# A change to a kernel

A Trainium2 kernel in raw Bass. Each change is traced through the code before it is run; then its result is given, and at the end why.

## The inputs

From the reference program:

~~~python
kernel_name = 'mk_prb_d1_jaxref_r8_16d3a0'
~~~

The reference program's inputs, by name, type and shape:

~~~text
L0_attn_u: float32 [16, 512, 128]
L0_attn_dt: float32 [64]
L0_attn_A: float32 [64]
L0_attn_Bmat: float32 [128, 64]
L0_attn_C: float32 [64, 128]
L0_attn_D: float32 [128]
L0_attn_norm_w: float32 [128]
L0_ffn_wqkv: float32 [2, 128, 1536]
L0_ffn_q_scale: float32 [2, 64]
L0_ffn_k_scale: float32 [2, 64]
L0_ffn_wo: float32 [2, 512, 128]
L0_ffn_ln_g: float32 [2, 128]
L0_ffn_ln_b: float32 [2, 128]
L0_ffn_w1: float32 [2, 128, 682]
L0_ffn_b1: float32 [2, 682]
L0_ffn_w2: float32 [2, 341, 128]
L0_ffn_b2: float32 [2, 128]
~~~

## The kernel

This version passes the check below. Parts that the changes do not touch are left out, as marked.

~~~python
from contextlib import ExitStack
import numpy as np
import concourse.bass as bass
from concourse import mybir
F32 = mybir.dt.float32
F32R = mybir.dt.float32r
BF16 = mybir.dt.bfloat16
ALU = mybir.AluOpType
ACT = mybir.ActivationFunctionType
AX = mybir.AxisListType
P = 128
NB = 16
SEQ = 512
D = 128
TILES = SEQ // P
HEADS = 8
PAIRS = HEADS // 2
DH = 64
WIN = 64
INNER = HEADS * DH
HID = D * 4 * 2 // 3
LAYERS = 2
S = 64
HB = 3
# ... lines 25 to 27 left out
MASKED = -1e30
STEPS = LAYERS * NB
# ... lines 30 to 44 left out
def masks():
# ... lines 46 to 49 left out
    own, before, none = k <= q, k >= q, np.zeros((WIN, WIN), bool)
# ... lines 51 to 53 left out
    add = lambda m: np.where(m, np.float32(0), np.float32(MASKED)).astype(np.float32)
# ... lines 55 to 61 left out
def wait(eng, sem, value):
    if not (isinstance(value, int) and value <= 0):
        eng.wait_ge(sem, value)
# ... lines 65 to 69 left out
        def sb(name, shape, dt=F32):
            return ctx.enter_context(nc.sbuf_tensor(name, shape, dt))
        w = {
            "ident": sb("ident", [P, P]),
            "ident_b": sb("ident_b", [P, P], BF16),
# ... lines 75 to 84 left out
            "wo": sb("wo", [P, LAYERS, PAIRS, D]),
# ... lines 86 to 94 left out
def first_pass(nc, ctx, i, u_tok, acc_tok, w):
    def sb(name, shape, dt=F32):
        return ctx.enter_context(nc.sbuf_tensor(name, shape, dt))
    def pb(name, shape, dt=F32):
        return ctx.enter_context(nc.psum_tensor(name, shape, dt))
# ... lines 100 to 123 left out
    mv = sb("mv", [P, 2, TILES, 2])
# ... lines 125 to 178 left out
    def _(sp):
        sp.dma_start(u[:, 0], u_tok[0]).then_inc(u_in[0], 16)
        for dst, src in early:
            sp.dma_start(dst, src).then_inc(early_in, 16)
        sp.dma_start(u[:, 1], u_tok[1]).then_inc(u_in[1], 16)
        for dst, src in late:
            sp.dma_start(dst, src).then_inc(late_in, 16)
        with sp.Fori(1, NB // 2) as p:
            for half in range(2):
                sp.wait_ge(acc_ready, 2 * p + (half - 1))
                sp.dma_start(u[:, half], u_tok[2 * p + half]).then_inc(u_in[half], 16)
# ... lines 190 to 203 left out
    def _(dve):
# ... lines 205 to 210 left out
        nc.vector.tensor_scalar(b_mat[:, :], b_raw[:, :], norm_w[:, 0:1], None, ALU.mult).then_inc(b_ready, 1)
# ... lines 212 to 232 left out
        def step(b, half, p):
# ... lines 234 to 243 left out
            nc.vector.tensor_scalar(var_eps[:, half], mv[:, half, :, 1], 1e-5, None, ALU.add).then_inc(u_var, 1)
            dve.wait_ge(u_rstd, b + 1)
            wait(dve, xn_turned, b - 1)
            wait(dve, un_ready, b - 1)
# ... lines 248 to 252 left out
            nc.vector.tensor_scalar(sums_eps[:, half], sums[:, half], 1.0 / D, 1e-6, ALU.mult, ALU.add).then_inc(sums_var, 1)
            dve.wait_ge(driven, b + 1)
            wait(dve, y_done, b - 1)
            nc.vector.tensor_tensor_scan(states[:, half], decay[:, :], drive[:, half], 0.0,
                                         ALU.mult, ALU.add).then_inc(scanned, 1)
            dve.wait_ge(y_done, b + 1)
            wait(dve, acc_out[half], 16 * p)
            nc.vector.tensor_tensor(acc[:, half].rearrange("p t d -> p (t d)"), p_y[half][:, :],
                                    u[:, half].rearrange("p t d -> p (t d)"), ALU.add).then_inc(acc_ready, 1)
        pairs(dve, step)
        dve.wait_ge(late_in, 16 * len(late))
        nc.vector.tensor_copy(w["ident_b"][:, :], w["ident"][:, :])
# ... lines 265 to 267 left out
        for l in range(LAYERS):
# ... lines 269 to 273 left out
            nc.vector.tensor_scalar(w1_scaled[:, l], w1_raw[:, l], ln_g[:, l:l + 1], None, ALU.mult).then_inc(w1_ready, 1)
# ... lines 275 to 287 left out
    def _(act):
# ... lines 289 to 292 left out
        def step(b, half, p):
            act.wait_ge(xn_ready, b + 1)
            wait(act, sums_var, b - 1)
# ... lines 296 to 303 left out
            nc.scalar.copy(w["xT"][:, bass.ds(b * SEQ, SEQ)], p_x[half][:, :]).then_inc(x_copied, 1)
            act.wait_ge(rms_ready, b + 1)
            wait(act, un_turned, b - 1)
# ... lines 307 to 310 left out
            nc.scalar.copy(unT[:, half], p_u[half][:, :]).then_inc(un_copied, 1)
# ... lines 312 to 317 left out
        for half in range(2):
            act.wait_ge(acc_out[half], 16 * (NB // 2))
        act.wait_ge(late_in, 16 * len(late))
        for l in range(LAYERS):
            nc.scalar.copy(w["wqkv_hi"][:, l], wqkv_raw[:, l]).then_inc(hi_split, 1)
            act.wait_ge(w1_ready, l + 1)
            nc.scalar.copy(w["w1_hi"][:, l], w1_scaled[:, l]).then_inc(hi_split, 1)
    @block.tensor
    def _(pe):
# ... lines 327 to 329 left out
        def step(b, half, p):
            pe.wait_ge(xn_ready, b + 1)
            wait(pe, x_copied, b - 1)
            for t in range(TILES):
                last = nc.tensor.transpose(p_x[half][:, t * P:(t + 1) * P], xn[:, half, t], w["ident"][:, :])
# ... lines 335 to 337 left out
                last = nc.tensor.transpose(p_u[half][:, t * P:(t + 1) * P], un[:, half, t], w["ident"][:, :])
# ... lines 339 to 342 left out
            wait(pe, acc_ready, b - 1)
# ... lines 344 to 351 left out
        pe.wait_ge(x_copied, NB)
# ... lines 353 to 359 left out
def layer_steps(nc, ctx, acc_tok, out_tok, w):
    def sb(name, shape, dt=F32):
        return ctx.enter_context(nc.sbuf_tensor(name, shape, dt))
    def pb(name, shape, dt=F32):
        return ctx.enter_context(nc.psum_tensor(name, shape, dt))
    def sem(name):
        return ctx.enter_context(nc.semaphore(name))
    xT = w["xT"]
    h_hi = sb("h_hi", [P, SEQ], F32R)
    h_lo = sb("h_lo", [P, SEQ], F32R)
# ... lines 370 to 376 stand in the diff
    qT = sb("qT", [P, PAIRS, P])
    qT_hi = sb("qT_hi", [P, PAIRS, P], F32R)
    kT = sb("kT", [P, PAIRS, WIN + SEQ])
    kT_hi = sb("kT_hi", [P, PAIRS, WIN + SEQ], F32R)
    v_own = sb("v_own", [P, TILES, HEADS, DH + 1])
    v_mix = sb("v_mix", [P, TILES, HEADS, DH + 1])
    mx = sb("mx", [P, 2, PAIRS])
    mx_b = sb("mx_b", [P, 2, 2 * PAIRS], BF16)
    mxT = sb("mxT", [2 * HEADS, P], BF16)
    probs = [sb(f"probs{g}", [P, PAIRS, 2, WIN]) for g in range(2)]
    rden = sb("rden", [P, 2, PAIRS])
    o_tok = sb("o_tok", [P, PAIRS, 2, DH])
    oT = sb("oT", [P, PAIRS, SEQ])
    x1 = sb("x1", [P, SEQ])
    h2 = sb("h2", [P, SEQ + 1])
    stats = sb("stats_f", [P, TILES, 6])
    spare = sb("spare_f", [P, 1])
    mv = sb("mv_f", [P, TILES, 2])
    var_eps = sb("var_eps_f", [P, TILES])
    rs = sb("rs", [P, TILES])
    h2_tok = sb("h2_tok", [P, TILES, P])
    hn = sb("hn", [P, TILES, P])
    hn_hi = sb("hn_hi", [P, SEQ], F32R)
    hn_lo = sb("hn_lo", [P, SEQ], F32R)
    gate = sb("gate", [HM, HB, SEQ])
    gated = sb("gated", [HM, HB, SEQ])
    x2 = sb("x2", [P, SEQ])
    acc = sb("acc", [P, SEQ])
    result = sb("result", [P, SEQ])
# ... lines 406 to 414 stand in the diff
    zeroed = sem("zeroed")
    h_hi_ready, h_lo_ready = sem("h_hi_ready"), sem("h_lo_ready")
    qk_done, v_done, sq_done, v_copied = sem("qk_done"), sem("v_done"), sem("sq_done"), sem("v_copied")
    rot_done, ss_sum, ss_ready, rn_ready = sem("rot_done"), sem("ss_sum"), sem("ss_ready"), sem("rn_ready")
    added, qkn_ready, q_turned, k_turned = sem("added"), sem("qkn_ready"), sem("q_turned"), sem("k_turned")
    qT_ready, q_hi_ready, kT_ready = sem("qT_ready"), sem("q_hi_ready"), sem("kT_ready")
    v_mixed = [sem(f"v_mixed{t}") for t in range(TILES)]
    s_done, max_done, mx_hi, mx_ready = sem("s_done"), sem("max_done"), sem("mx_hi"), sem("mx_ready")
    mx_turned, mxT_ready, st_done, p_ready = sem("mx_turned"), sem("mxT_ready"), sem("st_done"), sem("p_ready")
    pv_done, den_ready, o_ready, o_turned, oT_ready = sem("pv_done"), sem("den_ready"), sem("o_ready"), sem("o_turned"), sem("oT_ready")
    wo_done, x1_ready, h2_ready, h2_turned, h2_copied = sem("wo_done"), sem("x1_ready"), sem("h2_ready"), sem("h2_turned"), sem("h2_copied")
    stat_done, mv_done, var_ready, rs_ready = sem("stat_done"), sem("mv_done"), sem("var_ready"), sem("rs_ready")
    hn_ready, hn_turned, hn_hi_ready, hn_lo_ready = sem("hn_ready"), sem("hn_turned"), sem("hn_hi_ready"), sem("hn_lo_ready")
    gate_done, up_done, gelu_ready, gated_ready = sem("gate_done"), sem("up_done"), sem("gelu_ready"), sem("gated_ready")
    w2_done, x2_ready, x2_turned, ffn_done = sem("w2_done"), sem("x2_ready"), sem("x2_turned"), sem("ffn_done")
    acc_in, result_ready, out_stored = sem("acc_in"), sem("result_ready"), sem("out_stored")
    def run(eng, step):
        step(0, 0, None, None)
        step(1, 0, 0, None)
        with eng.Fori(2, NB) as s:
            step(s, 0, 0, 0)
        step(NB, 1, 0, 0)
        step(NB + 1, 1, 1, 0)
        with eng.Fori(NB + 2, STEPS) as s:
            step(s, 1, 1, 1)
        step(STEPS, None, 1, 1)
        step(STEPS + 1, None, None, 1)
# ... lines 442 to 449 stand in the diff
        def step(s, layer, before, tail):
            for t, n, new, scored, weighed, begun, ended in slots(s, layer, before, tail):
                if new:
# ... lines 453 to 460 stand in the diff
        sp.dma_start(acc[:, :].rearrange("p (t d) -> p t d", t=TILES), acc_tok[0]).then_inc(acc_in, 16)
        run(sp, step)
    @block.gpsimd
    def _(pool):
        def step(s, layer, before, tail):
            for t, n, new, scored, weighed, begun, ended in slots(s, layer, before, tail):
                if new:
                    pool.wait_ge(ss_ready, n + 1)
# ... lines 469 to 483 stand in the diff
    @block.scalar
# ... lines 485 to 496 stand in the diff
            nc.scalar.activation(gate[0:r, j], p_v[0:r, :], ACT.Gelu,
                                 bias=w["b1"][0:r, layer, HB + j:HB + j + 1]).then_inc(gelu_ready, 1)
        def exp(m, g):
            act.wait_ge(st_done, 2 * m + g + 1)
            wait(act, pv_done, 2 * m + g - 1)
            nc.scalar.activation(probs[g][:, :, :, :].rearrange("p j w q -> p (j w q)"),
# ... lines 503 to 549 stand in the diff
        act.wait_ge(zeroed, 8)
        split_rounded(0)
        run(act, step)
        act.wait_ge(out_stored, 16 * NB)
    @block.vector
    def _(dve):
        def split_rest(s):
            at = (s % NB) * SEQ
            dve.wait_ge(h_hi_ready, s + 1)
            nc.vector.tensor_tensor(h_lo[0:WIN, :], xT[0:WIN, bass.ds(at, SEQ)], h_hi[0:WIN, :].bitcast(F32), ALU.subtract)
            nc.vector.tensor_tensor(h_lo[WIN:P, 1:SEQ], xT[WIN:P, bass.ds(at, SEQ - 1)],
                                    h_hi[WIN:P, 1:SEQ].bitcast(F32), ALU.subtract).then_inc(h_lo_ready, 1)
        def weighed_mean(m, g):
            dve.wait_ge(pv_done, 2 * m + g + 1)
            nc.vector.reciprocal(rden[:, g, :], p_oh[:, :, DH]).then_inc(den_ready, 1)
            dve.wait_ge(den_ready, 2 * m + g + 1)
# ... lines 566 to 575 stand in the diff
            q_k = p_qk[:, :, :].rearrange("p a (h d) -> p a h d", h=HEADS)
            return nc.vector.tensor_tensor(rot_b[:, :, :, nc_half], q_k[:, :, :, other],
                                           w["sin"][:, layer, t, :, nc_half].unsqueeze(2).to_broadcast([P, 2, HEADS, 32]), ALU.mult)
        def cosine_part(layer, t):
            return nc.vector.tensor_tensor(rot_a[:, :, :, :], p_qk[:, :, :].rearrange("p a (h d) -> p a h d", h=HEADS),
                                           w["cos"][:, layer, t].unsqueeze(2).to_broadcast([P, 2, HEADS, DH]), ALU.mult)
        def gated_values(k, layer, j):
            r = HROWS[j]
            dve.wait_ge(up_done, HB * (k - 1) + j + 1)
            dve.wait_ge(gelu_ready, HB * (k - 1) + j + 1)
            nc.vector.scalar_tensor_tensor(gated[0:r, j], p_t[0:r, :], w["b1"][0:r, layer, j:j + 1], gate[0:r, j],
# ... lines 587 to 654 stand in the diff
                    last.then_inc(stat_done, 1)
                    dve.wait_ge(stat_done, s)
                    nc.vector.memset(spare[:, :], 0.0)
                    for c in range(TILES):
                        last = nc.vector.bn_aggr(mv[:, c], stats[:, c])
# ... lines 660 to 666 stand in the diff
                                                       ALU.add, ALU.add).then_inc(ffn_done, 1)
                    else:
                        b = s - NB - 2
                        nc.vector.scalar_tensor_tensor(x2[:, :], p_v[:, :], w["b2"][:, 1:2], x1[:, :],
                                                       ALU.add, ALU.add).then_inc(x2_ready, 1)
# ... lines 672 to 679 stand in the diff
        nc.vector.memset(v_mix[:, :, :, DH:DH + 1], 1.0).then_inc(zeroed, 1)
        nc.vector.memset(v_mix[WIN:P, 0, :, 0:DH], 0.0).then_inc(zeroed, 1)
        nc.vector.memset(h_hi[WIN:P, 0:1].bitcast(F32), 0.0).then_inc(zeroed, 1)
        nc.vector.memset(h_lo[WIN:P, 0:1].bitcast(F32), 0.0).then_inc(zeroed, 1)
        nc.vector.memset(h2[WIN:P, 0:1], 0.0).then_inc(zeroed, 1)
        split_rest(0)
        run(dve, step)
    @block.tensor
    def _(pe):
        def project(s, layer, t, n, parts):
            tok = slice(P * t, P * (t + 1))
            for part in parts:
                dst = [p_qk[:, 0, :], p_qk[:, 1, :], p_v[:, :]][part]
                cols = slice(INNER * part, INNER * (part + 1))
                nc.tensor.matmul(dst, h_hi[:, tok], w["wqkv_lo"][:, layer, cols], start=True, stop=False)
                nc.tensor.matmul(dst, h_lo[:, tok], w["wqkv_hi"][:, layer, cols], start=False, stop=False)
                last = nc.tensor.matmul(dst, h_hi[:, tok], w["wqkv_hi"][:, layer, cols], start=False, stop=True)
            return last
        def project_qk(s, layer, t, n):
            if t == 0:
                pe.wait_ge(h_hi_ready, s + 1)
# ... lines 701 to 750 stand in the diff
                pe.wait_ge(mxT_ready, m + 1)
            dst = p_st[g]
            nc.tensor.matmul(dst, w["ident_b"][:, :], w["k_mask"][:, min(u, 1), :].unsqueeze(1).to_broadcast([P, PAIRS, P]),
                             start=True, stop=False, skip_group_check=True)
            for j in range(PAIRS):
                nc.tensor.matmul(dst[:, j, :], w["sel"][:, 2 * j + g, :], mxT[:, :], start=False, stop=False, skip_group_check=True)
            even, before, odd = WIN + P * u, P * u, 2 * WIN + P * u
            for j in range(PAIRS):
                nc.tensor.matmul(dst[0:WIN, j, :], kT[rows, j, even:even + WIN], qT[rows, j, :],
                                 start=False, stop=True, skip_group_check=True)
                nc.tensor.matmul(dst[WIN:P, j, 0:WIN], kT[rows, j, before:before + WIN], qT[rows, j, 0:WIN],
                                 start=False, stop=True, skip_group_check=True)
                last = nc.tensor.matmul(dst[WIN:P, j, WIN:P], kT[rows, j, odd:odd + WIN], qT[rows, j, WIN:P],
                                        start=False, stop=True, skip_group_check=True)
# ... lines 765 to 771 stand in the diff
                for win, v in ((0, v_mix), (1, v_own)):
                    last = nc.tensor.matmul(p_oh[WIN * win:WIN * (win + 1), j, :], probs[g][:, j, win, :], v[:, u, 2 * j + g, :],
                                            start=True, stop=True, skip_group_check=True)
            last.then_inc(pv_done, 1)
        def hidden(k, layer, j, a):
            r = HROWS[j]
            dst, done = (p_v, gate_done) if a else (p_t, up_done)
            at = a * HID + HM * j
            cols = slice(at, at + r)
            nc.tensor.matmul(dst[0:r, :], w["w1_lo"][:, layer, cols], hn_hi[:, :], start=True, stop=False)
            nc.tensor.matmul(dst[0:r, :], w["w1_hi"][:, layer, cols], hn_lo[:, :], start=False, stop=False)
            nc.tensor.matmul(dst[0:r, :], w["w1_hi"][:, layer, cols], hn_hi[:, :], start=False, stop=True).then_inc(done, 1)
        def turn(dst, src, done):
# ... lines 785 to 881 stand in the diff
           "k_scale": "L0_ffn_k_scale", "wo": "L0_ffn_wo", "ln_g": "L0_ffn_ln_g", "ln_b": "L0_ffn_ln_b",
           "w1": "L0_ffn_w1", "b1": "L0_ffn_b1", "w2": "L0_ffn_w2", "b2": "L0_ffn_b2"}
def kernel(**inputs):
    import concourse.bacc as bacc
    from concourse.bass_utils import run_bass_kernel_spmd
    nc = bacc.Bacc("TRN2", target_bir_lowering=False, num_devices=1)
    rot_cos, rot_sin = rotary_tables()
    q_mask, k_mask = masks()
    arrays = {name: np.ascontiguousarray(inputs[full]) for name, full in _INPUTS.items()}
# ... lines 891 to 898 left out
~~~

## The check

Each version is built for the chip and then run in the instruction-level simulator with its race detector on. The run must end, and the outputs must be finite and agree with the reference within bounds. A version can fail by a data race, a semaphore race, a deadlock, NaN or inf, wrong values, a read of memory that it has not written, or a refusal by the build. The simulator fills memory that was never written with NaN and refuses most reads of bytes that still belong to an earlier tile.

## Change 1, to the kernel above

~~~diff
--- before.py
+++ after.py
@@ -370,7 +370,7 @@
     sq = sb("sq", [P, 2 * HEADS, DH])
     rot_a = sb("rot_a", [P, 2, HEADS, DH])
     rot_b = sb("rot_b", [P, 2, HEADS, DH])
-    qk_n = sb("qk_n", [P, 2 * HEADS, DH])
+    qk_n = sb("qk_n", [P, 2, 2 * HEADS, DH])
     ss = sb("ss", [P, 2 * HEADS])
     ss_clip = sb("ss_clip", [P, 2 * HEADS])
     rn = sb("rn", [P, 2 * HEADS])
@@ -406,9 +406,9 @@
     p_qk = pb("p_qk", [P, 2, INNER])
     p_v = pb("p_v", [P, 512])
     p_t = pb("p_t", [P, 512])
-    p_s = pb("p_s", [P, 2, 512])
-    p_st6 = pb("p_st6", [P, PAIRS, P])
-    p_st = [p_st6[:, :, :], p_s[:, 1, :].rearrange("p (j q) -> p j q", j=PAIRS)]
+    p_bank = {bank: pb(f"p_bank{bank}", [P, 512])[:, :] for bank in (4, 5, 6)}
+    p_query = [p_bank[bank][:, 0:2 * (P + WIN)] for bank in (4, 5, 6, 4)]
+    p_st = [p_bank[bank].rearrange("p (j q) -> p j q", j=PAIRS) for bank in (6, 5)]
     p_o = pb("p_o", [P, 512])
     p_oh = p_o[:, 0:PAIRS * (DH + 1)].rearrange("p (j d) -> p j d", j=PAIRS)
     p_mx = p_o[0:2 * HEADS, 384:448].bitcast(BF16)
@@ -442,8 +442,8 @@
     def slots(s, layer, before, tail):
         new, old = layer is not None, before is not None
         for t in range(TILES):
-            yield (t, 4 * s + t, new, (new if t >= 1 else old), (new if t >= 2 else old),
-                   old and t >= 2, tail is not None and t < 2)
+            yield (t, 4 * s + t, new, (new if t >= 2 else old), (new if t >= 3 else old),
+                   old and t == 3, tail is not None and t < 3)
     block = ctx.enter_context(nc.Block())
     @block.sync
     def _(sp):
@@ -453,8 +453,9 @@
                     sp.wait_ge(v_copied, n + 1)
                     sp.dma_start(v_mix[0:WIN, t, :, 0:DH], v_own[0:WIN, t, :, 0:DH]).then_inc(v_mixed[t], 16)
                     if t < TILES - 1:
+                        wait(sp, pv_done, 2 * (n - 3) + 2)
                         sp.dma_start(v_mix[WIN:P, t + 1, :, 0:DH], v_own[WIN:P, t, :, 0:DH]).then_inc(v_mixed[t], 16)
-                if tail == 1 and t == 1 and not (isinstance(s, int) and s == STEPS + 1):
+                if tail == 1 and t == 2 and not (isinstance(s, int) and s == STEPS + 1):
                     b = s - NB - 1
                     sp.wait_ge(out_stored, 16 * b)
                     sp.dma_start(acc[:, :].rearrange("p (t d) -> p t d", t=TILES), acc_tok[b]).then_inc(acc_in, 16)
@@ -469,15 +470,15 @@
                     wait(pool, qkn_ready, n)
                     nc.gpsimd.tensor_tensor(rn[:, :], ss_clip[:, :], w["minus_half"][:, :], ALU.pow).then_inc(rn_ready, 1)
                     pool.wait_ge(rot_done, n + 1)
-                    wait(pool, k_turned, n)
-                    nc.gpsimd.tensor_tensor(qk_n[:, :, :].rearrange("p h d -> p (h d)"),
+                    wait(pool, k_turned, n - 1)
+                    nc.gpsimd.tensor_tensor(qk_n[:, t % 2].rearrange("p h d -> p (h d)"),
                                             rot_a[:, :, :, :].rearrange("p a h d -> p (a h d)"),
                                             rot_b[:, :, :, :].rearrange("p a h d -> p (a h d)"), ALU.add).then_inc(added, 1)
                     pool.wait_ge(rn_ready, n + 1)
                     pool.wait_ge(added, n + 1)
-                    nc.gpsimd.tensor_tensor(qk_n[:, :, :], qk_n[:, :, :],
+                    nc.gpsimd.tensor_tensor(qk_n[:, t % 2], qk_n[:, t % 2],
                                             rn[:, :].unsqueeze(2).to_broadcast([P, 2 * HEADS, DH]), ALU.mult).then_inc(qkn_ready, 1)
-                if begun and t == 2:
+                if begun:
                     pool.wait_ge(var_ready, s)
                     nc.gpsimd.tensor_tensor(rs[:, :], var_eps[:, :], w["minus_half"][:, 0:TILES], ALU.pow).then_inc(rs_ready, 1)
         run(pool, step)
@@ -485,12 +486,12 @@
     def _(act):
         def split_rounded(s):
             at = (s % NB) * SEQ
-            wait(act, v_done, 4 * s)
+            wait(act, qk_done, 4 * s)
             nc.scalar.copy(h_hi[0:WIN, :], xT[0:WIN, bass.ds(at, SEQ)])
             nc.scalar.copy(h_hi[WIN:P, 1:SEQ], xT[WIN:P, bass.ds(at, SEQ - 1)]).then_inc(h_hi_ready, 1)
-        def copy_v(n, t):
-            act.wait_ge(v_done, n + 1)
-            nc.scalar.copy(v_own[:, t, :, 0:DH], p_v[:, :].rearrange("p (h d) -> p h d", h=HEADS)).then_inc(v_copied, 1)
+        def copy_o(r, v):
+            act.wait_ge(o_turned, r + 1)
+            nc.scalar.copy(oT[:, :, P * v:P * (v + 1)], p_t[:, :].rearrange("p (j c) -> p j c", j=PAIRS)).then_inc(oT_ready, 1)
         def gelu(k, layer, j):
             r = HROWS[j]
             act.wait_ge(gate_done, HB * (k - 1) + j + 1)
@@ -503,47 +504,48 @@
                                  p_st[g].rearrange("p j q -> p (j q)"), ACT.Exp, scale=QK_SCALE).then_inc(p_ready, 1)
         def step(s, layer, before, tail):
             for t, n, new, scored, weighed, begun, ended in slots(s, layer, before, tail):
-                m, u = n - 1, (t - 1) % TILES
+                m, u = n - 2, (t - 2) % TILES
+                if scored:
+                    act.wait_ge(k_turned, m + 1)
+                    tile = slice(WIN + P * u, WIN + P * (u + 1))
+                    k_blocks = p_bank[4].rearrange("p (j c) -> p j c", j=PAIRS)
+                    nc.scalar.copy(kT_hi[:, :, tile], k_blocks)
+                    nc.scalar.copy(kT[:, :, tile], k_blocks).then_inc(kT_ready, 1)
+                if new:
+                    act.wait_ge(v_done, n + 1)
+                    nc.scalar.copy(v_own[:, t, :, 0:DH], p_v[:, :].rearrange("p (h d) -> p h d", h=HEADS)).then_inc(v_copied, 1)
+                if weighed and not begun:
+                    copy_o(n - 3, (t - 3) % TILES)
+                if ended and t == 1:
+                    gelu(s - 1, tail, 0)
+                if ended and t == 2:
+                    gelu(s - 1, tail, 2)
                 if new:
                     act.wait_ge(qk_done, n + 1)
                     wait(act, ss_ready, n)
                     nc.scalar.activation(sq[:, :, :].rearrange("p h d -> p (h d)"), p_qk[:, :, :].rearrange("p a d -> p (a d)"),
                                          ACT.Square).then_inc(sq_done, 1)
-                if scored:
-                    act.wait_ge(k_turned, m + 1)
-                    tile = slice(WIN + P * u, WIN + P * (u + 1))
-                    k_blocks = p_s[:, 0, :].rearrange("p (j c) -> p j c", j=PAIRS)
-                    nc.scalar.copy(kT_hi[:, :, tile], k_blocks)
-                    nc.scalar.copy(kT[:, :, tile], k_blocks).then_inc(kT_ready, 1)
-                if ended and t == 0:
-                    gelu(s - 1, tail, 1)
-                if new:
-                    copy_v(n, t)
-                if begun and t == 3:
-                    act.wait_ge(hn_turned, s)
-                    nc.scalar.copy(hn_hi[:, :], p_v[:, :]).then_inc(hn_hi_ready, 1)
-                if begun and t == 2:
+                if new and t == 3 and not (isinstance(s, int) and s + 1 == STEPS):
+                    split_rounded(s + 1)
+                if begun:
+                    if weighed:
+                        copy_o(n - 3, 0)
                     act.wait_ge(x1_ready, s)
                     nc.scalar.copy(h2[0:WIN, 0:SEQ], x1[0:WIN, :])
                     nc.scalar.copy(h2[WIN:P, 1:SEQ + 1], x1[WIN:P, :]).then_inc(h2_ready, 1)
-                if weighed:
-                    v = (t - 2) % TILES
-                    act.wait_ge(o_turned, n - 1)
-                    nc.scalar.copy(oT[:, :, P * v:P * (v + 1)], p_t[:, :].rearrange("p (j c) -> p j c", j=PAIRS)).then_inc(oT_ready, 1)
-                if new and t == 3 and not (isinstance(s, int) and s + 1 == STEPS):
-                    split_rounded(s + 1)
-                if begun and t == 3:
-                    gelu(s, before, 0)
-                if ended and t == 0:
-                    gelu(s - 1, tail, 2)
+                elif ended and t == 1:
+                    gelu(s - 1, tail, 1)
                 if scored:
                     exp(m, 0)
-                if begun and t == 2:
+                if begun:
                     act.wait_ge(h2_turned, s)
                     nc.scalar.copy(h2_tok[:, :, :].rearrange("p t d -> p (t d)"), p_v[:, :]).then_inc(h2_copied, 1)
+                if ended and t == 0:
+                    act.wait_ge(hn_turned, s - 1)
+                    nc.scalar.copy(hn_hi[:, :], p_v[:, :]).then_inc(hn_hi_ready, 1)
                 if scored:
                     exp(m, 1)
-                if tail == 1 and t == 1:
+                if tail == 1 and t == 2:
                     b = s - NB - 2
                     act.wait_ge(result_ready, b + 1)
                     act.dma_start(out_tok[b], result[:, :].rearrange("p (t d) -> p t d", t=TILES)).then_inc(out_stored, 16)
@@ -566,10 +568,11 @@
             wait(dve, o_turned, m)
             nc.vector.tensor_tensor(o_tok[:, :, g, :], p_oh[:, :, 0:DH],
                                     rden[:, g, :].unsqueeze(2).to_broadcast([P, PAIRS, DH]), ALU.mult).then_inc(o_ready, 1)
-        def maxima(m, g):
-            dve.wait_ge(s_done, 2 * m + g + 1)
-            nc.vector.tensor_reduce(mx[:, g, :].rearrange("p (a b) -> p a b", a=2),
-                                    p_s[:, :, 0:2 * (P + WIN)].rearrange("p a (b c) -> p a b c", b=2), AX.X, ALU.max).then_inc(max_done, 1)
+        def maxima(m, unit):
+            g, b = unit // 2, unit % 2
+            dve.wait_ge(s_done, 4 * m + unit + 1)
+            nc.vector.tensor_reduce(mx[:, g, 2 * b:2 * b + 2],
+                                    p_query[unit].rearrange("p (b c) -> p b c", b=2), AX.X, ALU.max).then_inc(max_done, 1)
         def sine_part(layer, t, half):
             nc_half = slice(32 * half, 32 * half + 32)
             other = slice(32 - 32 * half, 64 - 32 * half)
@@ -587,68 +590,56 @@
                                            ALU.add, ALU.mult).then_inc(gated_ready, 1)
         def step(s, layer, before, tail):
             for t, n, new, scored, weighed, begun, ended in slots(s, layer, before, tail):
-                m, u = n - 1, (t - 1) % TILES
-                if weighed:
-                    weighed_mean(n - 2, 0)
+                m = n - 2
                 if scored:
                     dve.wait_ge(q_turned, m + 1)
                     nc.vector.tensor_copy(qT[:, :, :].rearrange("p j c -> p (j c)"), p_t[:, :]).then_inc(qT_ready, 1)
                     dve.wait_ge(qT_ready, m + 1)
                     nc.vector.tensor_copy(qT_hi[:, :, :], qT[:, :, :]).then_inc(q_hi_ready, 1)
                 if weighed:
-                    weighed_mean(n - 2, 1)
-                if new and not (begun and t == 3):
-                    dve.wait_ge(sq_done, n + 1)
-                    wait(dve, added, n)
-                    sine_part(layer, t, 0)
-                if scored:
-                    maxima(m, 0)
-                if new:
-                    dve.wait_ge(sq_done, n + 1)
-                    nc.vector.tensor_reduce(ss[:, :], sq[:, :, :], AX.X, ALU.add).then_inc(ss_sum, 1)
-                if begun and t == 3:
-                    dve.wait_ge(rs_ready, s)
-                    wait(dve, hn_turned, s - 1)
-                    for c in range(TILES):
-                        last = nc.vector.tensor_scalar(hn[:, c], h2_tok[:, c], mv[:, c, 0:1], rs[:, c:c + 1],
-                                                       ALU.subtract, ALU.mult)
-                    last.then_inc(hn_ready, 1)
-                if new:
-                    dve.wait_ge(ss_sum, n + 1)
-                    wait(dve, rn_ready, n)
-                    nc.vector.tensor_scalar(ss_clip[:, :], ss[:, :], 1e-24, None, ALU.max).then_inc(ss_ready, 1)
-                if scored:
-                    maxima(m, 1)
-                    dve.wait_ge(max_done, 2 * m + 2)
+                    weighed_mean(n - 3, 0)
+                    weighed_mean(n - 3, 1)
+                if scored:
+                    for unit in range(4):
+                        maxima(m, unit)
+                    dve.wait_ge(max_done, 4 * m + 4)
                     wait(dve, mx_turned, m)
                     nc.vector.tensor_copy(mx_b[:, 0, :], mx[:, :, :].rearrange("p g j -> p (g j)")).then_inc(mx_hi, 1)
                     dve.wait_ge(mx_hi, m + 1)
                     nc.vector.tensor_tensor(mx_b[:, 1, :], mx[:, :, :].rearrange("p g j -> p (g j)"), mx_b[:, 0, :],
                                             ALU.subtract).then_inc(mx_ready, 1)
-                if new and begun and t == 3:
+                    dve.wait_ge(mx_turned, m + 1)
+                    nc.vector.tensor_copy(mxT[:, :], p_mx).then_inc(mxT_ready, 1)
+                if ended and t == 0:
+                    dve.wait_ge(rs_ready, s - 1)
+                    wait(dve, hn_turned, s - 2)
+                    for c in range(TILES):
+                        last = nc.vector.tensor_scalar(hn[:, c], h2_tok[:, c], mv[:, c, 0:1], rs[:, c:c + 1],
+                                                       ALU.subtract, ALU.mult)
+                    last.then_inc(hn_ready, 1)
+                if ended and t == 1:
+                    gated_values(s - 1, tail, 0)
+                if new:
+                    dve.wait_ge(sq_done, n + 1)
+                    nc.vector.tensor_reduce(ss[:, :], sq[:, :, :], AX.X, ALU.add).then_inc(ss_sum, 1)
+                if ended and t == 2:
+                    gated_values(s - 1, tail, 2)
+                if new:
                     wait(dve, added, n)
                     sine_part(layer, t, 0)
-                if ended and t == 0:
-                    gated_values(s - 1, tail, 1)
-                if new:
+                    dve.wait_ge(ss_sum, n + 1)
+                    wait(dve, rn_ready, n)
+                    nc.vector.tensor_scalar(ss_clip[:, :], ss[:, :], 1e-24, None, ALU.max).then_inc(ss_ready, 1)
                     sine_part(layer, t, 1)
-                if scored:
-                    dve.wait_ge(mx_turned, m + 1)
-                    nc.vector.tensor_copy(mxT[:, :], p_mx).then_inc(mxT_ready, 1)
-                if begun and t == 2:
+                if begun:
                     x_at = bass.ds((s - 1 - NB * before) * SEQ, SEQ)
                     dve.wait_ge(wo_done, s)
                     nc.vector.tensor_tensor(x1[:, :], p_v[:, :], xT[:, x_at], ALU.add).then_inc(x1_ready, 1)
-                if begun and t == 3:
-                    dve.wait_ge(hn_hi_ready, s)
-                    nc.vector.tensor_tensor(hn_lo[:, :], p_v[:, :], hn_hi[:, :].bitcast(F32), ALU.subtract).then_inc(hn_lo_ready, 1)
                 if new:
                     cosine_part(layer, t).then_inc(rot_done, 1)
-                if begun and t == 3:
-                    gated_values(s, before, 0)
-                if ended and t == 0:
-                    gated_values(s - 1, tail, 2)
-                if begun and t == 2:
+                if new and t == 3 and not (isinstance(s, int) and s + 1 == STEPS):
+                    split_rest(s + 1)
+                if begun:
                     dve.wait_ge(h2_copied, s)
                     for c in range(TILES):
                         last = nc.vector.bn_stats(stats[:, c], h2_tok[:, c])
@@ -660,7 +651,12 @@
                     last.then_inc(mv_done, 1)
                     dve.wait_ge(mv_done, s)
                     nc.vector.tensor_scalar(var_eps[:, :], mv[:, :, 1], 1e-5, None, ALU.add).then_inc(var_ready, 1)
+                if ended and t == 0:
+                    dve.wait_ge(hn_hi_ready, s - 1)
+                    nc.vector.tensor_tensor(hn_lo[:, :], p_v[:, :], hn_hi[:, :].bitcast(F32), ALU.subtract).then_inc(hn_lo_ready, 1)
                 if ended and t == 1:
+                    gated_values(s - 1, tail, 1)
+                if ended and t == 2:
                     dve.wait_ge(w2_done, s - 1)
                     if tail == 0:
                         nc.vector.scalar_tensor_tensor(xT[:, bass.ds((s - 2) * SEQ, SEQ)], p_v[:, :], w["b2"][:, 0:1], x1[:, :],
@@ -672,8 +668,6 @@
                         dve.wait_ge(x2_turned, b + 1)
                         dve.wait_ge(acc_in, 16 * (b + 1))
                         nc.vector.tensor_tensor(result[:, :], p_v[:, :], acc[:, :], ALU.add).then_inc(result_ready, 1)
-                if new and t == 3 and not (isinstance(s, int) and s + 1 == STEPS):
-                    split_rest(s + 1)
         nc.vector.memset(kT[:, :, 0:WIN], 0.0).then_inc(zeroed, 1)
         nc.vector.memset(kT_hi[:, :, 0:WIN].bitcast(F32), 0.0).then_inc(zeroed, 1)
         nc.vector.memset(v_own[:, :, :, DH:DH + 1], 1.0).then_inc(zeroed, 1)
@@ -701,50 +695,57 @@
                 pe.wait_ge(h_lo_ready, s + 1)
             wait(pe, rot_done, n)
             project(s, layer, t, n, (0, 1)).then_inc(qk_done, 1)
-        def project_v(s, layer, t, n, before, tail):
+        def project_v(s, layer, t, n, tail):
             wait(pe, v_copied, n)
             if tail is not None:
+                k = s - 1
                 if t == 0:
-                    pe.wait_ge(gelu_ready, HB * (s - 2) + 2)
+                    pe.wait_ge(h2_copied, k)
                 if t == 1:
-                    pe.wait_ge(gelu_ready, HB * (s - 1))
+                    pe.wait_ge(hn_lo_ready, k)
                 if t == 2:
-                    pe.wait_ge(*((ffn_done, s - 1) if tail == 0 else (result_ready, s - NB - 1)))
-            if t == 3 and before is not None:
-                pe.wait_ge(h2_copied, s)
+                    pe.wait_ge(gelu_ready, HB * (k - 1) + 2)
+                if t == 3:
+                    wait_tail_read(s, tail)
             project(s, layer, t, n, (2,)).then_inc(v_done, 1)
+        def wait_tail_read(s, tail):
+            if tail == 0:
+                pe.wait_ge(ffn_done, s - 1)
+            else:
+                pe.wait_ge(result_ready, s - NB - 1)
         def turn_qk(s, m, t, tail):
             pe.wait_ge(qkn_ready, m + 1)
             wait(pe, oT_ready, m - 1)
-            if tail is not None and t == 0:
-                pe.wait_ge(gated_ready, HB * (s - 2) + 1)
-            if tail is not None and t == 1:
+            if tail is not None and t == 2:
+                pe.wait_ge(gated_ready, HB * (s - 2) + 2)
+            if tail is not None and t == 3:
                 pe.wait_ge(gated_ready, HB * (s - 1))
-            flat = qk_n[:, :, :].rearrange("p h d -> p (h d)")
+            flat = qk_n[:, t % 2].rearrange("p h d -> p (h d)")
             for j in range(PAIRS):
                 last = nc.tensor.transpose(p_t[:, P * j:P * (j + 1)], flat[:, P * j:P * (j + 1)], w["ident"][:, :])
             last.then_inc(q_turned, 1)
-            wait(pe, max_done, 2 * m)
+            wait(pe, max_done, 4 * m)
             for j in range(PAIRS):
-                last = nc.tensor.transpose(p_s[:, 0, P * j:P * (j + 1)], flat[:, INNER + P * j:INNER + P * (j + 1)], w["ident"][:, :])
+                last = nc.tensor.transpose(p_bank[4][:, P * j:P * (j + 1)], flat[:, INNER + P * j:INNER + P * (j + 1)], w["ident"][:, :])
             last.then_inc(k_turned, 1)
-        def scores_by_query(m, u, g):
-            rows = slice(DH * g, DH * (g + 1))
-            if g == 0:
-                pe.wait_ge(q_hi_ready, m + 1)
-                pe.wait_ge(kT_ready, m + 1)
-                wait(pe, p_ready, 2 * m)
-            else:
-                pe.wait_ge(max_done, 2 * m + 1)
-            for bank in range(2):
-                nc.tensor.matmul(p_s[:, bank, 0:2 * (P + WIN)].rearrange("p (b c) -> p b c", b=2), w["ident_b"][:, :],
+        def scores_by_query(m, u):
+            for unit in range(4):
+                g, b = unit // 2, unit % 2
+                rows = slice(DH * g, DH * (g + 1))
+                if unit == 0:
+                    pe.wait_ge(q_hi_ready, m + 1)
+                    pe.wait_ge(kT_ready, m + 1)
+                if unit == 1:
+                    wait(pe, p_ready, 2 * m)
+                if unit == 3:
+                    pe.wait_ge(max_done, 4 * m + 1)
+                nc.tensor.matmul(p_query[unit].rearrange("p (b c) -> p b c", b=2), w["ident_b"][:, :],
                                  w["q_mask"][:, min(u, 1), :].unsqueeze(1).to_broadcast([P, 2, P + WIN]),
                                  start=True, stop=False, skip_group_check=True)
-                for b in range(2):
-                    j = 2 * bank + b
-                    last = nc.tensor.matmul(p_s[:, bank, b * (P + WIN):(b + 1) * (P + WIN)], qT_hi[rows, j, :],
-                                            kT_hi[rows, j, P * u:P * (u + 1) + WIN], start=False, stop=True, skip_group_check=True)
-            last.then_inc(s_done, 1)
+                for c in range(2):
+                    last = nc.tensor.matmul(p_query[unit][:, c * (P + WIN):(c + 1) * (P + WIN)], qT_hi[rows, 2 * b + c, :],
+                                            kT_hi[rows, 2 * b + c, P * u:P * (u + 1) + WIN], start=False, stop=True, skip_group_check=True)
+                last.then_inc(s_done, 1)
         def scores_by_key(m, u, g):
             rows = slice(DH * g, DH * (g + 1))
             if g == 0:
@@ -765,7 +766,7 @@
             last.then_inc(st_done, 1)
         def weigh(s, m, u, g):
             if g == 0:
-                pe.wait_ge(v_mixed[u], (32 if u < TILES - 1 else 16) * (s if u >= 2 else s + 1))
+                pe.wait_ge(v_mixed[u], (32 if u < TILES - 1 else 16) * (s + 1 if u == 0 else s))
             pe.wait_ge(p_ready, 2 * m + g + 1)
             wait(pe, o_ready, 2 * m + g)
             for j in range(PAIRS):
@@ -785,97 +786,81 @@
             for c in range(TILES):
                 last = nc.tensor.transpose(dst[:, P * c:P * (c + 1)], src(c), w["ident"][:, :])
             last.then_inc(done, 1)
-        def turn_maxima(n, weighed):
-            if weighed:
-                pe.wait_ge(o_ready, 2 * (n - 2) + 2)
-            pe.wait_ge(mx_ready, n)
-            nc.tensor.transpose(p_mx, mx_b[:, :, :].rearrange("p a h -> p (a h)"), w["ident_b"][:, :]).then_inc(mx_turned, 1)
         def step(s, layer, before, tail):
             for t, n, new, scored, weighed, begun, ended in slots(s, layer, before, tail):
-                u, v = (t - 1) % TILES, (t - 2) % TILES
+                u, v, k = (t - 2) % TILES, (t - 3) % TILES, s - 1
+                if scored:
+                    turn_qk(s, n - 2, t, tail)
+                if weighed:
+                    weigh(s, n - 3, v, 0)
+                if new:
+                    project_v(s, layer, t, n, tail)
+                if weighed:
+                    weigh(s, n - 3, v, 1)
+                if scored:
+                    scores_by_query(n - 2, u)
+                if ended and t >= 1:
+                    if new:
+                        pe.wait_ge(v_copied, n + 1)
+                    pe.wait_ge(*((hn_lo_ready, k) if t == 1 else (gelu_ready, HB * (k - 1) + 2)))
+                    hidden(k, tail, 0 if t == 1 else 2, 1)
+                if weighed and not begun:
+                    turn_o(n, scored)
                 if new:
                     project_qk(s, layer, t, n)
-                if weighed:
-                    weigh(s, n - 2, v, 0)
-                if scored:
-                    turn_qk(s, n - 1, t, tail)
-                if weighed:
-                    weigh(s, n - 2, v, 1)
-                if ended and t == 0:
-                    pe.wait_ge(gelu_ready, HB * (s - 2) + 1)
-                    if new or scored:
-                        pe.wait_ge(v_copied, n)
-                    hidden(s - 1, tail, 1, 1)
-                elif new:
-                    project_v(s, layer, t, n, before, tail)
-                if scored:
-                    scores_by_query(n - 1, u, 0)
-                if ended and t == 0:
-                    pe.wait_ge(gated_ready, HB * (s - 2) + 1)
-                    if scored:
-                        pe.wait_ge(qT_ready, n)
-                    hidden(s - 1, tail, 1, 0)
-                if begun and t == 2:
+                if ended and t >= 1:
+                    if weighed:
+                        pe.wait_ge(oT_ready, n - 2)
+                    elif t == 2:
+                        pe.wait_ge(gated_ready, HB * (k - 1) + 2)
+                    hidden(k, tail, 0 if t == 1 else 2, 0)
+                if scored:
+                    if weighed:
+                        pe.wait_ge(o_ready, 2 * (n - 3) + 2)
+                    pe.wait_ge(mx_ready, n - 1)
+                    nc.tensor.transpose(p_mx, mx_b[:, :, :].rearrange("p a h -> p (a h)"), w["ident_b"][:, :]).then_inc(mx_turned, 1)
+                if begun:
                     pe.wait_ge(oT_ready, 4 * s)
                     if new:
                         pe.wait_ge(v_copied, n + 1)
                     elif tail is not None:
-                        pe.wait_ge(result_ready, s - NB - 1)
-                    for c in range(2):
-                        nc.tensor.matmul(p_v[:, :], w["wo"][:, before, c, :], oT[:, c, :], start=(c == 0), stop=False)
-                if scored:
-                    scores_by_query(n - 1, u, 1)
-                if begun and t == 2:
-                    for c in range(2, PAIRS):
-                        last = nc.tensor.matmul(p_v[:, :], w["wo"][:, before, c, :], oT[:, c, :], start=False, stop=(c == PAIRS - 1))
+                        wait_tail_read(s, tail)
+                    for c in range(PAIRS):
+                        last = nc.tensor.matmul(p_v[:, :], w["wo"][:, before, c, :], oT[:, c, :], start=(c == 0), stop=(c == PAIRS - 1))
                     last.then_inc(wo_done, 1)
-                if ended and t == 0 and new:
-                    project_v(s, layer, t, n, before, tail)
-                if begun and t == 3:
-                    pe.wait_ge(hn_ready, s)
-                    if new:
-                        pe.wait_ge(v_copied, n + 1)
+                    if weighed:
+                        turn_o(n, scored)
+                if scored:
+                    scores_by_key(n - 2, u, 0)
+                if begun:
+                    pe.wait_ge(h2_ready, s)
+                    turn(p_v, lambda c: h2[:, P * c:P * (c + 1)], h2_turned)
+                if ended and t == 0:
+                    pe.wait_ge(hn_ready, k)
+                    pe.wait_ge(*((v_copied, n + 1) if new else (h2_copied, k)))
                     turn(p_v, lambda c: hn[:, c], hn_turned)
-                if scored and begun:
-                    turn_maxima(n, weighed)
-                if weighed:
-                    pe.wait_ge(o_ready, 2 * (n - 2) + 2)
-                    if scored:
-                        pe.wait_ge(qT_ready, n)
-                    wait(pe, oT_ready, n - 2)
-                    if ended and t == 0:
-                        pe.wait_ge(gated_ready, HB * (s - 2) + 2)
-                    turn(p_t, lambda c: o_tok[:, c, :, :].rearrange("p g d -> p (g d)"), o_turned)
-                if scored and not begun:
-                    turn_maxima(n, weighed)
-                if begun and t == 3:
-                    pe.wait_ge(hn_lo_ready, s)
-                    hidden(s, before, 0, 1)
-                    wait(pe, oT_ready, n - 1 if weighed else 4 * s)
-                    hidden(s, before, 0, 0)
-                if ended and t == 0:
-                    pe.wait_ge(*((v_copied, n + 1) if new else (gelu_ready, HB * (s - 2) + 2)))
-                    hidden(s - 1, tail, 2, 1)
-                    pe.wait_ge(*((oT_ready, n - 1) if weighed else (gated_ready, HB * (s - 2) + 2)))
-                    hidden(s - 1, tail, 2, 0)
                 if ended and t == 1:
-                    pe.wait_ge(gated_ready, HB * (s - 1))
-                    if new:
-                        pe.wait_ge(v_copied, n + 1)
+                    pe.wait_ge(gelu_ready, HB * (k - 1) + 1)
+                    hidden(k, tail, 1, 1)
+                    pe.wait_ge(gated_ready, HB * (k - 1) + 1)
+                    hidden(k, tail, 1, 0)
+                if ended and t == 2:
+                    pe.wait_ge(gated_ready, HB * k)
                     for j in range(HB):
                         last = nc.tensor.matmul(p_v[:, :], w["w2"][0:HROWS[j], tail, j, :], gated[0:HROWS[j], j],
                                                 start=(j == 0), stop=(j == HB - 1))
                     last.then_inc(w2_done, 1)
                 if scored:
-                    scores_by_key(n - 1, u, 0)
-                if begun and t == 2:
-                    pe.wait_ge(h2_ready, s)
-                    turn(p_v, lambda c: h2[:, P * c:P * (c + 1)], h2_turned)
-                if scored:
-                    scores_by_key(n - 1, u, 1)
-                if ended and t == 1 and tail == 1:
+                    scores_by_key(n - 2, u, 1)
+                if ended and t == 2 and tail == 1:
                     pe.wait_ge(x2_ready, s - NB - 1)
                     turn(p_v, lambda c: x2[:, P * c:P * (c + 1)], x2_turned)
+        def turn_o(n, scored):
+            pe.wait_ge(o_ready, 2 * (n - 3) + 2)
+            if scored:
+                pe.wait_ge(qT_ready, n - 1)
+            wait(pe, oT_ready, n - 3)
+            turn(p_t, lambda c: o_tok[:, c, :, :].rearrange("p g d -> p (g d)"), o_turned)
         run(pe, step)
 _INPUTS = {"u": "L0_attn_u", "dt": "L0_attn_dt", "A": "L0_attn_A", "Bmat": "L0_attn_Bmat", "C": "L0_attn_C",
            "D": "L0_attn_D", "norm_w": "L0_attn_norm_w", "wqkv": "L0_ffn_wqkv", "q_scale": "L0_ffn_q_scale",
~~~

### Trace

**1. The diff, hunk by hunk.**
- `qk_n` gains a dimension of two, indexed by `t % 2`. That adds 4 KiB per partition.
- `p_s` and `p_st6` become `p_bank` 4, 5, 6. `p_query` uses 4, 5, 6, 4, `p_st` uses 6, 5, and the K transposes use bank 4.
- `slots`: scoring lags by two tiles, weighing by three. `begun` is t=3 and `ended` is t=0..2.
- sync: the second `v_mix` DMA waits on `pv_done`; the `acc` load moves to t=2.
- gpsimd: `k_turned` wait becomes n-1; `rs` is computed in every `begun` slot.
- scalar: `split_rounded` waits on `qk_done` instead of `v_done`; `copy_o` is new; the step is reordered.
- vector: `maxima` works per unit (four per tile); the step is reordered.
- tensor: `project_v` gets new tail waits, `turn_qk` and `scores_by_query` use the new banks, `weigh` has a new `v_mixed` count, `turn_o` is new, and the step is reordered so that `project_v` precedes `project_qk`.

**2. `qk_n` double buffer.** Does the Pool add overwrite a half still being turned? Tile n writes half `t % 2`, last used by tile n-2. `wait(pool, k_turned, n - 1)` means tiles 0..n-2 are turned. `turn_qk(s, n - 2, t, tail)` reads `qk_n[:, t % 2]`, and n-2 has the parity of t. The halves match, and that wait closes the reuse.

**3. Banks 4, 5, 6.** The K transposes into bank 4 wait `max_done, 4 * m`, so unit 3 of the previous tile has been read. Unit 0 waits `kT_ready, m + 1`, after ACT's copies out of bank 4. Units 1 and 2 use banks 5 and 6, where `exp(m-1)` read; unit 1 waits `p_ready, 2 * m`, which covers both. Unit 3 waits `max_done, 4 * m + 1`, so unit 0 was read. `scores_by_key` waits `mxT_ready, m + 1`, and DVE produces that only after `max_done, 4 * m + 4`. Every handover has a wait. `p_qk` takes two banks, `p_v`, `p_t` and `p_o` one each, plus these three: eight, which is all the Trainium skill's PSUM page gives.

**4. `v_mix` and its counts.** Tile n's second DMA writes slot t+1, last read by tile n-3. `weigh(n-3, 1)` comes after `project_v(n)` on PE, so `v_copied` alone would not cover it; `wait(sp, pv_done, 2 * (n - 3) + 2)` does. For n=4 that is 4, for n=1 it is negative and skipped. The weigh count: at t=3, u=0, tile 4s, so `s + 1` rounds; at t=0, u=1, tile 4s-3, so `s` rounds. Both agree with 32 increments per tile (16 for u=3).

**5. Bank 2 (`p_v`) through a step.** At t=0, `project_v` waits `h2_copied, k`, then hn is turned after `v_copied, n + 1`. At t=1, `hn_lo_ready, k` guards the projection, then hidden 0 and 1 pass through `gelu_ready`. At t=2 the gelu count of +2 guards, then hidden 2, then w2 after `gated_ready, HB * k`. At t=3 `wait_tail_read` guards. As regards the destination bank, this order closes.

**6. Source of `project_v`: `h_hi` and `h_lo`.** In the old step, `project_qk` ran first, and its lines at t==0 are `pe.wait_ge(h_hi_ready, s + 1)` and `pe.wait_ge(h_lo_ready, s + 1)`. `project_v` ran later on PE and inherited both. In the new step the order is `turn_qk`, `weigh(...,0)`, `project_v`, `weigh(...,1)`, `scores_by_query`, then `project_qk`. Does anything in the new `project_v` replace those waits?

Its body is printed whole: `wait(pe, v_copied, n)`, the branches under `if tail is not None`, and `project(s, layer, t, n, (2,))`. `project` has no wait and reads `h_hi[:, tok]` and `h_lo[:, tok]` as stationary operands.

First trip, s=0, t=0, n=0, before=tail=None: scored is False (`old` at t=0), weighed is False, new is True. So PE's first act in `run(pe, step)` is `project_v(0, 0, 0, 0, None)`. `wait(pe, v_copied, 0)` emits nothing, and tail is None. The matmul into `p_v` reads `h_hi[:, 0:128]` with no wait issued by PE in this block. Nothing else printed in the tensor block stands before `run(pe, step)`.

ACT writes `h_hi`, but for the column that a DVE memset fills: `act.wait_ge(zeroed, 8)`, then `split_rounded(0)`, which increments `h_hi_ready`. DVE writes `h_lo` in `split_rest(0)` after its memsets and after `h_hi_ready`. Neither can precede the matmul by program order, since the engines have separate streams; the Trainium skill's architecture page says they synchronise only through semaphores. The read is unordered with both writes, and on any plausible timing it comes first, because ACT first has to see eight DVE memsets.

**7. Later trips of the same read.** At s=1, t=0, tail is None again, so only `v_copied, 4` is waited on; `turn_qk` and `weigh` concern earlier tiles. `split_rounded(1)` comes after the square of tile 3 on ACT, whereas tile 3's `v_copied` came before it. PE's `qkn_ready` and `p_ready` waits there do not cover block 1's split. So the next block's read is unordered too. From s=2, `h2_copied, k` follows `split_rounded` on ACT and orders `h_hi`, but `split_rest` on DVE stands after `x1_ready`, so `h_lo` still has no closing wait before `project_v`.

**8. Reverse direction.** `split_rounded(s+1)` waits `qk_done, 4 * (s + 1)`. With `project_qk` now last on PE in each slot, that count also covers the earlier `project_v` reads, so the overwrite is ordered. Only the read side is open.

**9. Remaining order.** In slot t=1 ACT runs `gelu(s - 1, tail, 1)` before `exp(m, 0)`. PE issues `scores_by_key` 0 and `hidden(k, tail, 1, 1)` without needing this tile's exp, and `gated_values` 0 follows `mxT` on DVE. No cycle appears. In `begun`, `copy_o(n - 3, 0)` overwrites `oT` only after `o_turned`, which PE raises after the `wo` matmuls.

**10. Weighing.** The build and the bank handovers look sound and no cycle was found. The certain fault is the first `project_v`, which reads `h_hi` and `h_lo` with `h_hi_ready` and `h_lo_ready` waited on only later in `project_qk`. The forecast is a data race in SBUF between PE and ACT/DVE. Because the bytes are not yet filled on the first trip, an uninitialised read or NaN is the nearest alternative label.

Verdict before the run: it fails with a data race (chance of passing: 3 in 100).

### Result

The version read memory that it had not written, or went out of bounds.

~~~text
RuntimeError: Attempt to read data for sbuf tensor h_hi (id: 59) accessed memory that's potentially conflicting with
  - wqkv_raw (line 97, 
~~~

## Trying a fix

Steps 6 and 7 found this fault. The message names `h_hi`, the operand that `project_v` reads before the waits in `project_qk`; its bytes still carry `wqkv_raw`. The number 97 belongs to the `wqkv_raw` entry, where the message is cut. The fix puts both waits before `project_v`.

~~~diff
--- before.py
+++ after.py
@@ -697,4 +697,7 @@
             project(s, layer, t, n, (0, 1)).then_inc(qk_done, 1)
         def project_v(s, layer, t, n, tail):
+            if t == 0:
+                pe.wait_ge(h_hi_ready, s + 1)
+                pe.wait_ge(h_lo_ready, s + 1)
             wait(pe, v_copied, n)
             if tail is not None:
~~~

At t == 0 PE now waits for both splits before its first read of each block; the later tiles inherit this. The splits wait only on `qk_done` of the previous block, and `split_rest` on work that PE issued earlier, so no cycle appears. The waits in `project_qk` become redundant. The risk left is a second fault in the reordered steps, hidden because the first run stopped at its first projection; the printed counts agree on recount. Chance of passing: 80 in 100.

The patched version passed the check.

The pass confirms that the early read was the fault that stopped the run; the patched version was not run on a chip. It cures the fault: each block's first read follows both splits. The waits left in `project_qk` are redundant, and moving them would serve as well. No part of the change is given up. "The splits wait only on `qk_done`" is false: `split_rounded(0)` follows `act.wait_ge(zeroed, 8)`, and `split_rest` waits on `h_hi_ready`.

## Why change 1 failed

The deciding rule comes from the check as stated: most reads of bytes that still belong to an earlier tile are refused, this matmul's among them. Before the change, `project_qk` ran first on PE, so `project_v` inherited its two waits.

A chip could be harmed too: the Trainium skill's architecture page says engines synchronise only through semaphores, so the matmul could take stale bytes of the first pass (not run).

The trace in hindsight. Steps 6 and 7 found the cause. Step 10 went wrong in the label: "The forecast is a data race in SBUF between PE and ACT/DVE", with the uninitialised read only "the nearest alternative".

Step 6 already had the first trip reading ahead of ACT, which waits for eight memsets. `first_pass` and `layer_steps` each enter their own `sbuf_tensor` buffers, so reused space was a live possibility. The first read meets the refusal before the write that it would race with.

Step 3's bank handover holds: `scores_by_key` 0 writes bank 6 and 1 writes bank 5, and the `mxT_ready` wait follows all four maxima. Step 5 holds for the destination, as it says. Step 7's later unordered reads are closed in the patched version by the same waits, since they count `s + 1` for each block.

Step 7 was wrong that the `p_ready` wait at s=1, t=0 does not cover block 1's split. There `weigh(s, n - 3, v, 0)` weighs tile 1 and waits for `p_ready` to reach 3. ACT raises that in `exp(1, 0)`, which follows `split_rounded(1)` in its slot t=3. So `h_hi` was ordered before that read, and only `h_lo` was open, as from s=2.

Step 8's "project_qk now last on PE in each slot" is false too, since `scores_by_key` and other work follow it. It is only the later of the two projections, which is enough for its conclusion.

To carry over. When a change reorders instructions on one engine, list the waits that the moved reader inherited from what used to run before it. If its first trip then precedes the buffer's first write, expect a refused read of old or unwritten bytes rather than a reported race.
